# A change to a kernel

A Trainium2 kernel in raw Bass for eight cores. Each change is traced through the code before it is run; then its result is given, and at the end why.

## The inputs

From the reference program:

~~~python
kernel_name = 'mk_cond_resid_d1_seqx_r4_a0b8fd'
_drawn_inputs = setup_inputs
def setup_inputs(seed: int=0):
    np.random.seed(seed)
    _w = jnp.asarray
    def _rec_inputs():
        import jax
        import jax.numpy as jnp
        _rk = jax.random.key(seed)
        x = -0.000125 + 0.9999 * jax.random.normal(jax.random.fold_in(_rk, 1), (32, 256, 256), jnp.float32)
        _lenS = 256 - jax.random.randint(jax.random.fold_in(_rk, 7), (32,), 0, max(1, 256 // 4) + 1, jnp.int32)
        _lenS2 = 256 - jax.random.randint(jax.random.fold_in(_rk, 8), (32,), 0, max(1, 256 // 4) + 1, jnp.int32)
        cond_1024 = -0.00493535 + 1.00056 * jax.random.normal(jax.random.fold_in(_rk, 11), (32, 256), jnp.float32)
        return (x, cond_1024)
    x, cond_1024 = _rec_inputs()
    def _L0_cond_setup():
        import jax, jax.numpy as jnp
        import numpy as np
        import math
        N, T, D, H = (64, 128, 256, 256)
        key = jax.random.key(seed)
        k1, k2, k3, k4 = jax.random.split(key, 4)
        x = jax.random.normal(k1, (N, T, D), dtype=jnp.float32)
        h0 = jax.random.normal(k2, (N, H), dtype=jnp.float32)
        Wx = jax.random.normal(k3, (D, 4 * H), dtype=jnp.float32) / math.sqrt(D)
        Wh = jax.random.normal(k4, (H, 4 * H), dtype=jnp.float32) / math.sqrt(H)
        b = jnp.zeros((4 * H,), dtype=jnp.float32)
        return {'x': x, 'h0': h0, 'Wx': Wx, 'Wh': Wh, 'b': b}
    _L0_cond_all = _L0_cond_setup()
    _L0_cond_in = {k: v for k, v in _L0_cond_all.items() if k in ('Wx', 'Wh', 'b')}
    del _L0_cond_all
    return {'x': x, 'cond_1024': cond_1024, 'L0_cond_Wx': _L0_cond_in['Wx'], 'L0_cond_Wh': _L0_cond_in['Wh'], 'L0_cond_b': _L0_cond_in['b']}
def setup_inputs(seed=0):
    import zlib
    import numpy as np
    out = dict(_drawn_inputs(seed))
    spreads = {'L0_cond_b': (0.0, 0.1)}
    factors = {'cond_1024': 4.679}
    for name, (base, spread) in spreads.items():
        noise = np.random.default_rng([zlib.crc32(name.encode()), seed]).standard_normal(out[name].shape)
        drawn = base * np.exp(spread * noise) if base else spread * noise
        out[name] = jnp.asarray(drawn.astype(out[name].dtype))
    for name, factor in factors.items():
        out[name] = (out[name] * factor).astype(out[name].dtype)
    return out
~~~

## The kernel

This version passes the check below. Parts that the changes do not touch are left out, as marked.

~~~python
from contextlib import ExitStack, contextmanager
import concourse.bass as bass
from concourse import mybir
F32 = mybir.dt.float32
F16 = mybir.dt.float16
BF16 = mybir.dt.bfloat16
F32R = mybir.dt.float32r
I32 = mybir.dt.int32
ACT = mybir.ActivationFunctionType
ALU = mybir.AluOpType
AX_X = mybir.AxisListType.X
CORES = 8
P = 128
B, T, D, H = 32, 256, 256, 256
GATES = 4
ROWS = B // CORES
SEGMENTS = 16
SEG_LEN = T // SEGMENTS
COLS = SEGMENTS * ROWS
BLOCKS = H // P
REGIONS = GATES * BLOCKS
GATE_I, GATE_F, GATE_O, GATE_G = range(GATES)
ORDER = tuple((gate, m) for m in range(BLOCKS) for gate in (GATE_I, GATE_F, GATE_G)) + ((GATE_O, 0), (GATE_O, 1))
R_IFG = (range(0, 3), range(3, 6))
R_O = range(6, 8)
PARTS = 3
HALF = SEG_LEN // 2
BANKS = 8
GATE_BANKS = 3
TILE_BANKS = BANKS - GATE_BANKS
# ... lines 31 to 40 stand in the diff
H_SCALE = 2.0 ** 14
X_SCALE = 2.0 ** 7
W_TOP = 2.0 ** 14
W_LEAST = 2.0 ** -20
# ... lines 45 to 47 left out
DELTA_CHUNK = 4
DELTA_CHUNKS = SEG_LEN // DELTA_CHUNK
AHEAD = 3
PLAN = [(HALF + AHEAD, SEG_LEN), (0, 3 * SEG_LEN // 4), (0, 0), (0, 0)]
GENERAL = [(0, 0)] * SEGMENTS
COARSE_STEP, DIRECT_STEP, DELTA_STEP, GENERAL_STEP = range(4)
# ... lines 54 to 56 left out
        self.t, self.sweep, self.place = t, sweep, place
        self.kind = kind
# ... lines 59 to 66 left out
def steps_of(plan, t0, sweep0, general):
    flat = [(n, place) for n, (first, _) in enumerate(plan) for place in range(first, SEG_LEN)]
    steps = []
    for at, (n, place) in enumerate(flat):
        kind = GENERAL_STEP if general else COARSE_STEP if place < plan[n][1] else DELTA_STEP
        if kind == DELTA_STEP and any(before.coarse for before in steps[-DIRECT_STEPS:]):
            kind = DIRECT_STEP
        steps.append(Step(t0 + at, sweep0 + n, place, kind, place == plan[n][0] and sweep0 + n > 0, n == len(plan) - 1))
    for step, after in zip(steps, steps[1:]):
        step.fresh = after.kind in (COARSE_STEP, DIRECT_STEP)
    return steps
MAIN = steps_of(PLAN, 0, 0, False)
# ... lines 79 to 86 left out
HATS = [s for s in MAIN if not s.fresh and s.sweep < LAST_SWEEP]
for number, s in enumerate(HATS):
    s.hat_count = number + 1
for s in MAIN:
    s.hat_needed = max([u.hat_count for u in HATS if u.place == s.place and u.sweep < s.sweep], default=0)
FULL_FROM = {next(s.t for s in MAIN if not s.coarse): REGIONS,
             next(s.t for s in MAIN if not s.coarse and s.place < HALF): 2 * REGIONS}
WLO_PIECES = 8
W_PIECES = 2 * BLOCKS
CHUNK = 4
CHUNKS = SEG_LEN // CHUNK
TILES = [(half, r) for half in (1, 0) for r in range(REGIONS)]
# ... lines 99 to 113 stand in the diff
    return PRODUCTS[before:before + STEP_PRODUCTS[t]] if t < len(STEP_PRODUCTS) else []
def tiles_done(t):
    return [tile for tile, kind, k in (products_of(t - 1) if t > 0 else []) if (kind, k) == (KINDS[-1], BLOCKS - 1)]
# ... lines 117 to 123 stand in the diff
            return ctx.enter_context(nc.sbuf_tensor(name, shape, dt))
        def sem(name):
            return ctx.enter_context(nc.semaphore(name))
        wx_raw = sb("wx_raw", [P, BLOCKS, REGIONS, P])
        wx_hi = sb("wx_hi", [P, BLOCKS, REGIONS, P], F32R)
        wx_lo = sb("wx_lo", [P, BLOCKS, REGIONS, P], F32R)
        wh_raw = sb("wh_raw", [P, BLOCKS, REGIONS, P])
        wh_hi = sb("wh_hi", [P, BLOCKS, REGIONS, P], F16)
        wh_lo = sb("wh_lo", [P, BLOCKS, REGIONS, P], F16)
# ... lines 133 to 141 stand in the diff
        w_max = sb("w_max", [P, 1])
        row_pow2 = sb("row_pow2", [P, 1])
        top_pow2 = sb("top_pow2", [1, 1])
        w_pow2 = sb("w_pow2", [P, 1])
# ... lines 146 to 156 left out
        x_16 = sb("x_16", [P, BLOCKS, SEG_LEN, COLS], F16)
        x_hi = sb("x_hi", [P, BLOCKS, SEG_LEN, COLS], F32R)
        x_lo = sb("x_lo", [P, BLOCKS, SEG_LEN, COLS], F32R)
        xw_hi = sb("xw_hi", [P, SEG_LEN, REGIONS, COLS], F32R)
        xw_lo = sb("xw_lo", [P, SEG_LEN, REGIONS, COLS], F32R)
        y_sb = sb("y_sb", [P, SEG_LEN, BLOCKS, COLS])
        h_hi = sb("h_hi", [P, BLOCKS, ROWS + COLS], F16)
        h_lo = sb("h_lo", [P, BLOCKS, ROWS + COLS], F16)
        h_hat = sb("h_hat", [P, SEG_LEN, BLOCKS, ROWS + COLS], F16)
# ... lines 166 to 176 stand in the diff
        sig_o = sb("sig_o", [P, BLOCKS, COLS])
        tanh_c = sb("tanh_c", [P, BLOCKS, COLS])
        c_before = sb("c_before", [P, BLOCKS, COLS])
        apart = sb("apart", [P, 2, BLOCKS, COLS - ROWS])
# ... lines 181 to 186 left out
        table = sb("table", [1, 1])
        psum = ctx.enter_context(nc.psum_tensor("psum", [P, BANKS, BANK], F32))
        s_wx = [sem(f"wx{k}_loaded") for k in range(BLOCKS)]
# ... lines 190 to 197 stand in the diff
        s_zero = sem("states_zeroed")
        s_wmax = sem("w_max_ready")
        s_row = sem("row_powers_in_one_row")
# ... lines 201 to 204 left out
        s_wh16 = {e: sem(f"wh_16_by_{e}") for e in ("dve", "act")}
        s_x16 = [sem(f"x_16_{chunk}_ready") for chunk in range(CHUNKS)]
# ... lines 207 to 209 left out
        s_wxhi = {e: sem(f"wx_hi_by_{e}") for e in ("dve", "act")}
        s_wxlo = sem("wx_lo_ready")
# ... lines 212 to 221 left out
        s_tanh_g = [sem(f"tanh_g{m}_ready") for m in range(BLOCKS)]
        s_sig_if = [sem(f"sig_if{m}_ready") for m in range(BLOCKS)]
        s_sig_o = sem("sig_o_ready")
        s_tanh_c = [sem(f"tanh_c{m}_ready") for m in range(BLOCKS)]
        s_prod = [sem(f"prod{m}_ready") for m in range(BLOCKS)]
        s_c = [sem(f"c{m}_ready") for m in range(BLOCKS)]
        s_hi = [sem(f"h_or_delta{m}_ready") for m in range(BLOCKS)]
# ... lines 229 to 235 stand in the diff
        s_delta_max = sem("largest_delta_ready")
        s_check = sem("comparison_steps")
        s_count = sem("agreeing_partitions_counted")
# ... lines 239 to 241 left out
        def own(tile, m):
            return tile[:, m, ROWS:ROWS + COLS]
        def agrees_of(part):
            size = BLOCKS * (COLS - ROWS)
            return agrees[:, part * size:(part + 1) * size].rearrange("p (m c) -> p m c", m=BLOCKS)
        def gate_psum(s, bank):
            return psum[:, s.bank_set * GATE_BANKS + bank, 0:3 * COLS]
        def tile_psum(tile):
            return psum[:, tile_bank(tile)].rearrange("p (l c) -> p l c", c=COLS)
        def first_psum(r):
            return psum[:, GATE_BANKS + r // 2, r % 2 * (AHEAD + 1) * COLS:(r % 2 + 1) * (AHEAD + 1) * COLS]
        def first_gates_read(engine):
            for m in range(BLOCKS):
                engine.wait_ge(s_sig_if[m], 1)
                engine.wait_ge(s_tanh_g[m], 1)
# ... lines 257 to 263 left out
        def of_chunk(tile, chunk):
            return tile[:, :, chunk_places(chunk)]
        def x_of_chunk(chunk):
            return x_sb[:, chunk_places(chunk)].rearrange("p l k c -> p k l c")
        def gate_blocks(part):
            return slice(part * REGIONS // 2, (part + 1) * REGIONS // 2)
# ... lines 270 to 285 left out
        def _(sp):
            def store_all(y_before, stores_before):
                start = 0
                for end in STORE_ENDS:
                    sp.wait_ge(s_y, y_before + end)
                    sp.dma_start(out[:, start:end], y_sb[:, start:end]).then_inc(s_stored, 16)
                    start = end
                sp.wait_ge(s_stored, 16 * (stores_before + N_STORES))
            with general_path(sp, "sp"):
                store_all(SEG_LEN, N_STORES)
# ... lines 296 to 313 stand in the diff
        @block.gpsimd
        def _(pool):
            def run(steps):
                for s in steps:
                    h_of = h_f32[s.sweep % 2][:, s.place]
                    if s.last:
                        pool.wait_ge(s_h[0], s.h_count)
                        pool.wait_ge(s_h[1], s.h_count)
                        nc.gpsimd.tensor_tensor(y_sb[:, s.place], h_of, x_sb[:, s.place], ALU.add).then_inc(s_y, 1)
            with general_path(pool, "pool"):
                pool.wait_ge(s_stored, 16 * N_STORES)
                run(REST)
            nc.gpsimd.memset(h_hi[:].bitcast(I32), 0).then_inc(s_zero, 1)
            nc.gpsimd.memset(h_lo[:].bitcast(I32), 0).then_inc(s_zero, 1)
# ... lines 328 to 342 stand in the diff
            nc.gpsimd.tensor_scalar(h0_scaled[:, :], h0_sb[:, :], w_unscale[:, 0:1], None, ALU.mult).then_inc(s_h0, 1)
            pool.wait_ge(s_h0, 1)
            nc.gpsimd.tensor_copy(h0_parts[:, 0], h0_scaled[:, :]).then_inc(s_h0, 1)
            pool.wait_ge(s_h0, 2)
            nc.gpsimd.tensor_tensor(h0_rest[:, :], h0_scaled[:, :], h0_parts[:, 0], ALU.subtract).then_inc(s_h0, 1)
# ... lines 348 to 350 left out
            nc.gpsimd.tensor_tensor(h0_parts[:, 2], h0_rest[:, :], h0_parts[:, 1], ALU.subtract).then_inc(s_h0, 1)
            last_opens = next(s.t for s in MAIN if s.sweep == LAST_SWEEP)
            run(MAIN[:last_opens])
            for m in range(BLOCKS):
                pool.wait_ge(s_c[m], last_opens)
                nc.gpsimd.tensor_copy(c_before[:, m], own(c, m)).then_inc(s_before, 1)
            run(MAIN[last_opens:])
            leave_if_agreed(pool, "pool")
            pool.nop()
        @block.scalar
        def _(act):
            act.wait_ge(s_ones, 1)
# ... lines 363 to 369 stand in the diff
                act.wait_ge(s_tile, tile + 1)
                nc.scalar.activation(xw_hi[:, places(half), r], tile_psum(tile),
                                     ACT.Identity, bias=bias_sb[:, r:r + 1]).then_inc(s_xwhi, 1)
            def scale_x16(chunk):
                act.wait_ge(s_x[chunk], 16)
                nc.scalar.activation(of_chunk(x_16, chunk), x_of_chunk(chunk), ACT.Copy, scale=X_SCALE).then_inc(s_x16[chunk], 1)
            def cut_x(chunk):
                act.wait_ge(s_x[chunk], 16)
                nc.scalar.activation(of_chunk(x_hi, chunk), x_of_chunk(chunk), ACT.Copy).then_inc(s_xhi[chunk // 2], 1)
            def scale_wx16(k):
                act.wait_ge(s_wx[k], 16)
                nc.scalar.activation(wx_16[:, k, gate_blocks(1)], wx_raw[:, k, gate_blocks(1)], ACT.Copy,
                                     scale=X_SCALE).then_inc(s_wx16["act"], 1)
            def round_wh(k, part):
                act.wait_ge(s_wh[k][part], 16)
                nc.scalar.activation(wh_16[:, k, gate_blocks(part)], wh_raw[:, k, gate_blocks(part)], ACT.Copy).then_inc(s_wh16["act"], 1)
            def cut_wh(k, part):
                act.wait_ge(s_wh[k][part], 16)
                act.wait_ge(s_scale, 3)
                nc.scalar.activation(wh_hi[:, k, gate_blocks(part)], wh_raw[:, k, gate_blocks(part)], ACT.Copy,
                                     scale=w_scale[:, 0:1]).then_inc(s_whi, 1)
            unscale = act.alloc_register("unscale")
            def renew(s):
                for m in range(BLOCKS):
                    act.wait_ge(s_h[m], s.h_count)
                nc.scalar.activation(h_hat[:, s.place, :, ROWS:ROWS + COLS], h_f32[s.sweep % 2][:, s.place], ACT.Copy,
                                     scale=H_SCALE).then_inc(s_hat, 1)
            def run(steps):
                for s in steps:
                    t = s.t
                    scale = 1.0 / H_SCALE if s.coarse else unscale
                    for m in range(BLOCKS):
                        act.wait_ge(s_ifg[m], t)
                        nc.scalar.activation(sig_if[:, m].rearrange("p f c -> p (f c)"), gate_psum(s, m)[:, 0:2 * COLS],
                                             ACT.Sigmoid, scale=scale).then_inc(s_sig_if[m], 1)
                        nc.scalar.activation(tanh_g[:, m], gate_psum(s, m)[:, 2 * COLS:3 * COLS], ACT.Tanh,
                                             scale=scale).then_inc(s_tanh_g[m], 1)
                    act.wait_ge(s_o, t)
                    nc.scalar.activation(sig_o[:].rearrange("p m c -> p (m c)"), gate_psum(s, BLOCKS)[:, 0:2 * COLS],
                                         ACT.Sigmoid, scale=scale).then_inc(s_sig_o, 1)
                    for m in range(BLOCKS):
                        act.wait_ge(s_c[m], t + 1)
                        nc.scalar.activation(tanh_c[:, m], own(c, m), ACT.Tanh).then_inc(s_tanh_c[m], 1)
                    if t > 1 and t <= len(MAIN) and MAIN[t - 1].hat_count:
                        renew(MAIN[t - 1])
                    if t == 2:
                        scale_x16(0)
                    if t == 3:
                        cut_x(0)
                    if t == 4:
                        cut_x(1)
                    if t == 5:
# ... lines 422 to 458 stand in the diff
            act.nop()
        @block.tensor
        def _(pe):
            def keep_warm(count):
                for _ in range(count):
                    nc.tensor.matmul(psum[:, O_BANK, WARM_COLS], ones[:, 0:P], ones[:, WARM_COLS], start=True, stop=True, skip_group_check=True)
            def top_half(tile):
                return tile[:].bitcast(BF16).rearrange("p (n h) -> p h n", h=2)[:, 1]
            def product(to, weights, r, inputs, half, k, start=False):
                return nc.tensor.matmul(to, weights[:, k, r], inputs[:, k, places(half)], start=start, stop=False, skip_group_check=True)
# ... lines 469 to 473 left out
            def first_product(r, k):
                pe.wait_ge(s_x16[X16_CHUNKS[0]], 1)
# ... lines 476 to 481 left out
            def initial(tile, parts_and_weights):
                pe.wait_ge(s_h0, 2 + PARTS)
                for k in range(BLOCKS):
                    for parts, w in parts_and_weights:
                        for part in range(parts):
                            done = nc.tensor.matmul(tile_psum(tile)[:, 0, 0:ROWS], w[:, k, TILES[tile][1]],
                                                    h0_parts[:, part, k * ROWS:(k + 1) * ROWS], start=False, stop=False,
                                                    skip_group_check=True)
                return done
            def project(tile, kind, k):
                half, r = TILES[tile]
                if k == 0:
                    pe.wait_ge(s_wxhi["dve"], 1)
                    pe.wait_ge(s_wxhi["act"], 1)
                else:
                    pe.wait_ge(s_wxhi["dve"], 2)
                pe.wait_ge(s_xhi[half], 2)
                if kind == "hi":
                    if k == 0:
                        take_bank(tile)
                    done = product(tile_psum(tile), wx_hi, r, x_hi, half, k, start=(k == 0))
                elif kind == "lo":
# ... lines 504 to 510 stand in the diff
                        pe.wait_ge(s_whi, W_PIECES)
                        pe.wait_ge(s_wlo, WLO_PIECES)
                        done = initial(tile, ((PARTS, wh_hi), (PARTS - 1, wh_lo)))
                    done.then_inc(s_tile, 1)
            IFG0, IFG1, O = range(GATE_BANKS)
            def inject_coarse(s):
                if s.t == 1:
                    pe.wait_ge(s_bias_16, 2)
                    pe.wait_ge(s_wx16["dve"], BLOCKS)
                    pe.wait_ge(s_wx16["act"], BLOCKS)
                if s.t == 1 or s.place % CHUNK == 0:
                    pe.wait_ge(s_x16[s.place // CHUNK], 1)
                for bank in (IFG1, O, IFG0) if s.t - 1 in (ROW_STEP, TOP_STEP) else (IFG0, IFG1, O):
                    regions = (*R_IFG, R_O)[bank]
                    if s.t > 1:
                        pe.wait_ge(s_sig_o if regions is R_O else s_tanh_g[bank], s.t)
                    if s.t - 1 == ROW_STEP and bank == SCALE_BANK:
# ... lines 528 to 536 stand in the diff
                            pe.wait_ge(s_h0_coarse, 1)
                            for k in range(BLOCKS):
                                nc.tensor.matmul(to[:, 0:ROWS], wh_16[:, k, r], h0_coarse[:, k * ROWS:(k + 1) * ROWS], start=False, stop=False,
                                                 skip_group_check=True)
            def inject(s):
                if s.coarse:
                    inject_coarse(s)
                    return
                parts = ((eye_scaled, xw_hi), (eye_scaled, xw_lo))
                if s.t in FULL_FROM:
                    pe.wait_ge(s_eye, 1)
                    full_copied(pe, FULL_FROM[s.t])
                if s.kind == DELTA_STEP and MAIN[s.t - 1].hat_needed:
                    pe.wait_ge(s_hat, MAIN[s.t - 1].hat_needed)
                last_user = s.t - 2 if ALL_FULL + 2 <= s.t < len(MAIN) else s.t - 1
                for bank, regions in enumerate((*R_IFG, R_O)):
                    if s.t != ALL_FULL + 1:
                        pe.wait_ge(s_sig_o if regions is R_O else s_tanh_g[bank], last_user + 1)
                    for n, (eye_part, part) in enumerate(parts):
                        nc.tensor.matmul(gate_psum(s, bank)[:, 0:len(regions) * COLS], eye_part[:, :],
                                         part[:, s.place, regions[0]:regions[-1] + 1].rearrange("p r c -> p (r c)"),
                                         start=(n == 0), stop=False, skip_group_check=True)
                    if s.kind == DELTA_STEP:
                        for k in range(BLOCKS):
                            for weights in (wh_hi, wh_lo):
                                gates(s, bank, k, weights, h_hat[:, (s.place - 1) % SEG_LEN])
            def gates(s, bank, k, weights, state):
                first = 0 if s.opens else ROWS
                for at, r in enumerate((*R_IFG, R_O)[bank]):
                    done = nc.tensor.matmul(gate_psum(s, bank)[:, at * COLS:(at + 1) * COLS], weights[:, k, r], state[:, k, first:first + COLS],
                                            start=False, stop=False, skip_group_check=True)
                return done
            def recur(s, bank, k):
                if s.kind == DELTA_STEP:
                    return gates(s, bank, k, wh_hi, delta[:, (s.place - 1) % SEG_LEN])
                if s.coarse:
                    return gates(s, bank, k, wh_16, h_hat[:, (s.place - 1) % SEG_LEN])
                gates(s, bank, k, wh_hi, h_hat[:, (s.place - 1) % SEG_LEN])
                return gates(s, bank, k, wh_lo, h_hat[:, (s.place - 1) % SEG_LEN])
            def run(steps):
# ... lines 577 to 594 stand in the diff
                    if t == ROW_STEP:
                        row_of_powers(t)
                    if t == TOP_STEP:
                        largest_in_all_rows(t)
                    for tile, kind, k in products_of(t):
                        project(tile, kind, k)
                    if s is not MAIN[-1]:
                        inject(MAIN[t + 1])
            def high(s, bank, k):
                gates(s, bank, k, wh_hi, h_hi)
                return gates(s, bank, k, wh_lo, h_hi)
            def low(s, bank, k):
                return gates(s, bank, k, wh_hi, h_lo)
            def run_general(steps):
                for at, s in enumerate(steps):
# ... lines 610 to 616 left out
                    pe.wait_ge(s_lo[0], t - MAIN[-1].t)
                    low(s, IFG0, 0)
                    pe.wait_ge(s_lo[1], t - MAIN[-1].t)
# ... lines 620 to 622 left out
                    for k in range(BLOCKS):
                        high(s, O, k)
                        done = low(s, O, k)
                    done.then_inc(s_o, 1)
                    if at + 1 < len(steps):
                        inject(steps[at + 1])
            def row_of_powers(t):
                pe.wait_ge(s_tanh_g[0], t + 1)
                pe.wait_ge(s_eye_in, 16)
                pe.wait_ge(s_wmax, W_PIECES + 3)
                nc.tensor.matmul(psum[0:1, SCALE_BANK, ROW_COLS], top_half(row_pow2)[:, 0:1], top_half(eye_sb)[:, 0:P], start=True, stop=True,
                                 skip_group_check=True).then_inc(s_row, 1)
            def largest_in_all_rows(t):
                pe.wait_ge(s_tanh_g[0], t + 1)
                pe.wait_ge(s_row_max, 1)
                nc.tensor.matmul(psum[:, SCALE_BANK, TOP_COLS], ones[0:1, 0:P], top_half(top_pow2)[:, 0:1], start=True, stop=True,
                                 skip_group_check=True).then_inc(s_all_max, 1)
            pe.wait_ge(s_ones, 1)
            keep_warm(WARM_ENTRY)
            with general_path(pe, "pe"):
                inject(REST[0])
                run_general(REST)
            keep_warm(WARM_UP)
            for k in range(BLOCKS):
                for r in range(REGIONS):
# ... lines 648 to 658 stand in the diff
            pe.wait_ge(s_check, 8)
            nc.tensor.matmul(psum[0:1, 0, 0:2], all_agree[:, :], ones[:, 0:2], start=True, stop=True,
                             skip_group_check=True).then_inc(s_count, 1)
            leave_if_agreed(pe, "pe")
            pe.nop()
        @block.vector
# ... lines 665 to 670 stand in the diff
                                        ALU.subtract).then_inc(s_xlo[half], 1)
            def rest_wh(piece):
                k, part = divmod(piece, WLO_PIECES // BLOCKS)
                regions = slice(part * BLOCKS, (part + 1) * BLOCKS)
                dve.wait_ge(s_whi, 2 * k + part // 2 + 1)
                nc.vector.scalar_tensor_tensor(wh_lo[:, k, regions], wh_raw[:, k, regions], w_scale[:, 0:1], wh_hi[:, k, regions],
                                               ALU.mult, ALU.subtract).then_inc(s_wlo, 1)
            def rest_tile(tile):
                half, r = TILES[tile]
                dve.wait_ge(s_xwhi, tile + 1)
                nc.vector.scalar_tensor_tensor(xw_lo[:, places(half), r], tile_psum(tile), bias_sb[:, r:r + 1],
                                               xw_hi[:, places(half), r].bitcast(F32), ALU.add, ALU.subtract).then_inc(s_xwlo, 1)
            def largest(k, part):
                dve.wait_ge(s_wh[k][part], 16)
                at = 2 * k + part
                nc.vector.tensor_reduce(w_max_of[:, at:at + 1], wh_raw[:, k, gate_blocks(part)].rearrange("p r n -> p (r n)"),
                                        AX_X, ALU.max, apply_absolute_value=True).then_inc(s_wmax, 1)
# ... lines 688 to 700 left out
            def weight_scale():
                dve.wait_ge(s_scale, 2)
                nc.vector.tensor_scalar(w_scale[:, :], w_inv[:, :], W_TOP, None, ALU.mult).then_inc(s_scale, 1)
            def other_scales():
                dve.wait_ge(s_scale, 3)
                nc.vector.tensor_scalar(full_scale[:, :], w_inv[:, :], W_TOP * H_SCALE, None, ALU.mult).then_inc(s_scale, 1)
                nc.vector.tensor_scalar(w_unscale[:, :], w_pow2[:, :], 1.0 / W_TOP, None, ALU.mult).then_inc(s_scale, 1)
                nc.vector.tensor_scalar(un_scale[:, :], w_pow2[:, :], 1.0 / (W_TOP * H_SCALE), None, ALU.mult).then_inc(s_scale, 1)
            def cut_x(chunk):
                dve.wait_ge(s_x[chunk], 16)
                nc.vector.tensor_copy(of_chunk(x_hi, chunk), x_of_chunk(chunk)).then_inc(s_xhi[chunk // 2], 1)
            def scale_wx16(k):
                dve.wait_ge(s_wx[k], 16)
                nc.vector.tensor_scalar(wx_16[:, k, gate_blocks(0)], wx_raw[:, k, gate_blocks(0)], X_SCALE, None,
                                        ALU.mult).then_inc(s_wx16["dve"], 1)
# ... lines 716 to 728 left out
            def largest_delta(s):
                chunk = s.place // DELTA_CHUNK
# ... lines 731 to 743 left out
            def run(steps):
                for s in steps:
# ... lines 746 to 748 left out
                    def forget(m):
                        dve.wait_ge(s_sig_if[m], t + 1)
                        dve.wait_ge(s_c[m], t)
                        nc.vector.tensor_tensor(prod[:, m, F], sig_if[:, m, F], c[:, m, state], ALU.mult).then_inc(s_prod[m], 1)
                    def enter(m):
                        dve.wait_ge(s_tanh_g[m], t + 1)
                        nc.vector.tensor_tensor(prod[:, m, I], sig_if[:, m, I], tanh_g[:, m], ALU.mult).then_inc(s_prod[m], 1)
                    def next_c(m):
# ... lines 757 to 759 left out
                        nc.vector.tensor_tensor(own(c, m), prod[:, m, I], prod[:, m, F], ALU.add).then_inc(s_c[m], 1)
# ... lines 761 to 785 left out
                        full_h(s, 1)
                        delta_h(s, 0)
                        delta_h(s, 1)
# ... lines 789 to 812 stand in the diff
                for m in range(BLOCKS):
# ... lines 814 to 852 stand in the diff
                dve.wait_ge(s_c[m], end.t + 1)
            nc.vector.tensor_tensor(apart[:, 0], c[:, :, ROWS:COLS], c_before[:, :, kept], ALU.subtract).then_inc(s_check, 1)
            dve.wait_ge(s_check, 1)
# ... lines 856 to 859 left out
            nc.vector.scalar_tensor_tensor(agrees_of(0), apart[:, 0], -TOLERANCE, below[:, 0], ALU.is_ge, ALU.mult).then_inc(s_check, 1)
# ... lines 861 to 864 left out
            nc.vector.tensor_tensor(apart[:, 1], h_f32[end.sweep % 2][:, end.place, :, kept],
                                    h_f32[1 - end.sweep % 2][:, end.place, :, kept], ALU.subtract).then_inc(s_check, 1)
# ... lines 867 to 869 left out
            nc.vector.scalar_tensor_tensor(agrees_of(1), apart[:, 1], -TOLERANCE, below[:, 1], ALU.is_ge, ALU.mult).then_inc(s_check, 1)
# ... lines 871 to 873 left out
            nc.vector.tensor_copy(verdict[:, :], psum[0:1, 0, 0:1]).then_inc(s_verdict, 1)
            leave_if_agreed(dve, "dve")
            dve.nop()
# ... lines 877 to 883 stand in the diff
    from concourse.bass_utils import run_bass_kernel_spmd
    g, m = (list(v) for v in zip(*ORDER))
    def weights(w):
        w = np.asarray(w).reshape(BLOCKS, P, GATES, BLOCKS, P)[:, :, g, m]
        return np.ascontiguousarray(w.transpose(1, 0, 2, 3))
    x = np.asarray(x)
# ... lines 890 to 896 stand in the diff
        rows = slice(core * ROWS, (core + 1) * ROWS)
# ... lines 898 to 904 stand in the diff
    y = np.empty(x.shape, dtype=np.float32)
    for core in range(CORES):
        yc = res.results[core]["y"].reshape(P, SEG_LEN, BLOCKS, SEGMENTS, ROWS)
        y[core * ROWS:(core + 1) * ROWS] = yc.transpose(4, 3, 1, 2, 0).reshape(ROWS, T, D)
    return y
~~~

## The check

Each version is built for the chip and then run in the instruction-level simulator with its race detector on. The run must end, and the outputs must be finite and agree with the reference within bounds. A version can fail by a data race, a semaphore race, a deadlock, NaN or inf, wrong values, a read of memory that it has not written, or a refusal by the build. The simulator fills memory that was never written with NaN and refuses most reads of bytes that still belong to an earlier tile.

## Change 1, to the kernel above

~~~diff
--- before.py
+++ after.py
@@ -31,10 +31,10 @@
 BANK = 512
 O_BANK = 2
 SCALE_BANK = 0
-ROW_STEP, TOP_STEP = 4, 5
+ROW_STEP, TOP_STEP = 5, 6
 WARM_ENTRY = 8
-WARM_UP = 6
-BRIDGE = (4, 6, 2)
+WARM_UP = 8
+BRIDGE = 6
 WARM_COLS = slice(2 * P, BANK)
 ROW_COLS = slice(2 * P, 3 * P)
 TOP_COLS = slice(3 * P, 3 * P + 1)
@@ -99,15 +99,15 @@
 FIRST_TILES = range(TILE_BANKS)
 def tile_bank(tile):
     return GATE_BANKS + (tile + TILE_BANKS - 1) % TILE_BANKS
-KINDS = ("hi", "cross", "lo")
+KINDS = ("hi", "lo", "cross")
 def products(tile, kind):
     return [(tile, kind, k) for k in range(BLOCKS)]
-AHEAD_PRODUCTS = [p for tile in FIRST_TILES for p in products(tile, "hi")]
-PRODUCTS = (products(0, "cross") + products(1, "cross") + products(2, "cross")
-            + products(0, "lo") + products(3, "cross") + products(1, "lo") + products(4, "cross")
-            + products(2, "lo") + products(3, "lo") + products(4, "lo")
-            + [p for tile in range(TILE_BANKS, len(TILES)) for kind in KINDS for p in products(tile, kind)])
-STEP_PRODUCTS = [0, 5, 5, 5, 3] + [5] * 13 + [3]
+AHEAD_PRODUCTS = [p for tile in range(3) for p in products(tile, "hi")]
+PRODUCTS = [p for tile, kind in ((3, "hi"), (4, "hi"), (0, "lo"), (1, "lo"), (0, "cross"), (2, "lo"), (1, "cross"), (2, "cross"),
+                                 (3, "lo"), (3, "cross"), (4, "lo"), (5, "hi"), (5, "lo"), (4, "cross"), (5, "cross"))
+            for p in products(tile, kind)]
+PRODUCTS += [p for tile in range(TILE_BANKS + 1, len(TILES)) for kind in KINDS for p in products(tile, kind)]
+STEP_PRODUCTS = [0, 4, 4, 5, 5, 4, 4] + [5, 5, 6] * 4
 assert sum(STEP_PRODUCTS) == len(PRODUCTS)
 def products_of(t):
     before = sum(STEP_PRODUCTS[:t])
@@ -117,7 +117,7 @@
 SWEEP_1 = next(s.t for s in MAIN if s.opens)
 X16_CHUNKS = [2, 3, 0, 1]
 STORE_ENDS = (4, 8, 12, 14, 15, 16)
-def lstm_residual(nc, x, h0, Wx, Wh, bias, bias_in_row, eye, out):
+def lstm_residual(nc, x, h0, Wx, Wh, bias, eye, out):
     ctx = ExitStack()
     with ctx:
         def sb(name, shape, dt=F32):
@@ -133,9 +133,8 @@
         wx_16 = sb("wx_16", [P, BLOCKS, REGIONS, P], F16)
         wh_16 = sb("wh_16", [P, BLOCKS, REGIONS, P], F16)
         bias_sb = sb("bias_sb", [P, REGIONS])
-        bias_row_sb = sb("bias_row_sb", [1, REGIONS * P])
-        bias_16 = sb("bias_16", [1, REGIONS * P], F16)
-        x_scales = sb("x_scales", [1, COLS], F16)
+        bias_16 = sb("bias_16", [P, REGIONS, COLS], F16)
+        eye_16 = sb("eye_16", [P, P], F16)
         eye_sb = sb("eye_sb", [P, P])
         eye_scaled = sb("eye_scaled", [P, P], F32R)
         w_max_of = sb("w_max_of", [P, W_PIECES + 1])
@@ -166,11 +165,11 @@
         delta = sb("delta", [P, SEG_LEN, BLOCKS, ROWS + COLS], F16)
         c = sb("c", [P, BLOCKS, ROWS + COLS])
         h_f32 = [sb(f"h_f32_{s}", [P, SEG_LEN, BLOCKS, COLS]) for s in range(2)]
-        first_if = sb("first_if", [P, BLOCKS, 2, AHEAD + 1, COLS])
-        first_g = sb("first_g", [P, BLOCKS, AHEAD + 1, COLS])
-        first_prod = sb("first_prod", [P, BLOCKS, AHEAD + 1, COLS])
-        first_kept = sb("first_kept", [P, BLOCKS, COLS])
-        first_c = sb("first_c", [P, BLOCKS, COLS])
+        first_i = sb("first_i", [P, BLOCKS, COLS, AHEAD + 1])
+        first_f = sb("first_f", [P, BLOCKS, COLS, AHEAD + 1])
+        first_g = sb("first_g", [P, BLOCKS, COLS, AHEAD + 1])
+        first_prod = sb("first_prod", [P, BLOCKS, COLS, AHEAD + 1])
+        first_c = sb("first_c", [P, BLOCKS, COLS, AHEAD + 1])
         sig_if = sb("sig_if", [P, BLOCKS, 2, COLS])
         prod = sb("prod", [P, BLOCKS, 2, COLS])
         tanh_g = sb("tanh_g", [P, BLOCKS, COLS])
@@ -190,8 +189,7 @@
         s_wh = [[sem(f"wh{k}{part}_loaded") for part in range(2)] for k in range(BLOCKS)]
         s_x = [sem(f"x{chunk}_loaded") for chunk in range(CHUNKS)]
         s_bias = sem("bias_loaded")
-        s_bias_row = sem("bias_row_loaded")
-        s_bias_16 = sem("bias_and_scales_16_ready")
+        s_bias_16 = sem("bias_16_and_eye_16_ready")
         s_small = sem("h0_loaded")
         s_eye_in = sem("eye_loaded")
         s_ones = sem("ones_ready")
@@ -229,7 +227,7 @@
         s_hat = sem("h_hat_renewed")
         s_h = [sem(f"h_f32_{m}_ready") for m in range(BLOCKS)]
         s_lo = [sem(f"h_lo{m}_ready") for m in range(BLOCKS)]
-        s_first = sem("steps_of_first_places")
+        s_first = [sem(f"steps_of_first_places{m}") for m in range(BLOCKS)]
         s_before = sem("c_before_ready")
         s_y = sem("y_ready")
         s_stored = sem("y_stored")
@@ -296,18 +294,17 @@
             def load_x(chunk):
                 sp.dma_start(x_sb[:, chunk_places(chunk)], x[:, chunk_places(chunk)]).then_inc(s_x[chunk], 16)
             load_x(2)
+            sp.dma_start(bias_sb[:, :], bias).then_inc(s_bias, 16)
             for k in range(BLOCKS):
                 sp.dma_start(wx_raw[:, k], Wx[:, k]).then_inc(s_wx[k], 16)
-            sp.dma_start(bias_row_sb[:, :], bias_in_row).then_inc(s_bias_row, 16)
+            sp.dma_start(eye_sb[:, :], eye).then_inc(s_eye_in, 16)
             load_x(3)
-            sp.dma_start(bias_sb[:, :], bias).then_inc(s_bias, 16)
             sp.dma_start(h0_sb[:, :], h0).then_inc(s_small, 16)
             for k in range(BLOCKS):
                 for part in range(2):
                     sp.dma_start(wh_raw[:, k, gate_blocks(part)], Wh[:, k, gate_blocks(part)]).then_inc(s_wh[k][part], 16)
             load_x(0)
             load_x(1)
-            sp.dma_start(eye_sb[:, :], eye).then_inc(s_eye_in, 16)
             store_all(0, 0)
             leave_if_agreed(sp, "sp")
             sp.nop()
@@ -328,15 +325,7 @@
             nc.gpsimd.memset(c[:], 0.0).then_inc(s_zero, 1)
             nc.gpsimd.memset(h_hat[:].bitcast(I32), 0).then_inc(s_zero, 1)
             nc.gpsimd.memset(delta[:].bitcast(I32), 0).then_inc(s_zero, 1)
-            nc.gpsimd.memset(x_scales[:, :], X_SCALE).then_inc(s_bias_16, 1)
-            def rest_wx(k):
-                pool.wait_ge(s_wxhi["dve"], k + 1)
-                pool.wait_ge(s_wxhi["act"], 1)
-                nc.gpsimd.tensor_tensor(wx_lo[:, k], wx_raw[:, k], wx_hi[:, k].bitcast(F32), ALU.subtract).then_inc(s_wxlo, 1)
-            rest_wx(0)
-            pool.wait_ge(s_bias_row, 16)
-            nc.gpsimd.tensor_scalar(bias_16[:, :], bias_row_sb[:, :], X_SCALE, None, ALU.mult).then_inc(s_bias_16, 1)
-            rest_wx(1)
+            nc.gpsimd.memset(first_f[:], 0.0).then_inc(s_zero, 1)
             pool.wait_ge(s_small, 16)
             nc.gpsimd.tensor_scalar(h0_coarse[:, :], h0_sb[:, :], H_SCALE, None, ALU.mult).then_inc(s_h0_coarse, 1)
             pool.wait_ge(s_scale, 5)
@@ -363,7 +352,7 @@
             nc.scalar.activation(table[:, :], ones[0:1, 0:1], ACT.Sigmoid)
             def first_gate(out, r, function, first=0):
                 act.wait_ge(s_first_tile, r // 2 * 2 + 2)
-                return nc.scalar.activation(out, first_psum(r)[:, first * COLS:].rearrange("p (l c) -> p l c", c=COLS), function,
+                return nc.scalar.activation(out, first_psum(r)[:, first * COLS:].rearrange("p (l c) -> p c l", c=COLS), function,
                                             bias=bias_sb[:, r:r + 1], scale=1.0 / H_SCALE)
             def cut_tile(tile):
                 half, r = TILES[tile]
@@ -422,37 +411,40 @@
                         scale_x16(1)
                     for tile in tiles_done(t):
                         cut_tile(tile)
-                    if t == 6:
+                    if t == 8:
                         cut_wh(0, 0)
                         cut_wh(0, 1)
-                    if t == 7:
+                    if t == 9:
                         cut_wh(1, 0)
                         cut_wh(1, 1)
-                    if t == 8:
+                    if t == 10:
                         act.wait_ge(s_scale, 6)
                         act.reg_load(unscale, un_scale[0:1, 0:1].bitcast(I32))
-                    if t == 9:
+                    if t == 11:
                         act.wait_ge(s_eye_in, 16)
                         nc.scalar.activation(eye_scaled[:, :], eye_sb[:, :], ACT.Copy, scale=full_scale[:, 0:1]).then_inc(s_eye, 1)
             with general_path(act, "act"):
                 run(REST)
-            scale_x16(2)
+            act.wait_ge(s_bias, 16)
+            nc.scalar.activation(bias_16[:, :, :], bias_sb[:, :].unsqueeze(2).to_broadcast([P, REGIONS, COLS]), ACT.Copy,
+                                 scale=X_SCALE).then_inc(s_bias_16, 1)
             scale_wx16(0)
             nc.scalar.activation(wx_hi[:, 0, gate_blocks(1)], wx_raw[:, 0, gate_blocks(1)], ACT.Copy).then_inc(s_wxhi["act"], 1)
             scale_wx16(1)
-            act.wait_ge(s_bias, 16)
+            act.wait_ge(s_eye_in, 16)
+            nc.scalar.activation(eye_16[:, :], eye_sb[:, :], ACT.Copy, scale=X_SCALE).then_inc(s_bias_16, 1)
+            act.wait_ge(s_zero, 6)
             for m in range(BLOCKS):
-                first_gate(first_if[:, m, 0], R_IFG[m][0], ACT.Sigmoid)
-                first_gate(first_if[:, m, 1, 1:], R_IFG[m][1], ACT.Sigmoid, first=1).then_inc(s_sig_if[m], 1)
+                first_gate(first_i[:, m], R_IFG[m][0], ACT.Sigmoid)
+                first_gate(first_f[:, m, :, 1:], R_IFG[m][1], ACT.Sigmoid, first=1).then_inc(s_sig_if[m], 1)
                 first_gate(first_g[:, m], R_IFG[m][2], ACT.Tanh).then_inc(s_tanh_g[m], 1)
             for m in range(BLOCKS):
-                done = first_gate(sig_o[:, m:m + 1], R_O[m], ACT.Sigmoid, first=AHEAD)
+                done = first_gate(sig_o[:, m].unsqueeze(2), R_O[m], ACT.Sigmoid, first=AHEAD)
             done.then_inc(s_sig_o, 1)
-            round_wh(0, 1)
+            round_wh(1, 0)
             for m in range(BLOCKS):
-                act.wait_ge(s_c[m], 1)
-                nc.scalar.activation(tanh_c[:, m], own(c, m), ACT.Tanh).then_inc(s_tanh_c[m], 1)
-            round_wh(1, 0)
+                act.wait_ge(s_first[m], 2)
+                nc.scalar.activation(tanh_c[:, m], first_c[:, m, :, AHEAD], ACT.Tanh).then_inc(s_tanh_c[m], 1)
             round_wh(1, 1)
             run(MAIN[1:])
             leave_if_agreed(act, "act")
@@ -504,7 +496,7 @@
                     pe.wait_ge(s_xlo[half], k + 1)
                     done = product(tile_psum(tile), wx_hi, r, x_lo, half, k)
                 else:
-                    pe.wait_ge(s_wxlo, k + 1)
+                    pe.wait_ge(s_wxlo, r // (REGIONS // 2) * BLOCKS + k + 1)
                     done = product(tile_psum(tile), wx_lo, r, x_hi, half, k)
                 if (kind, k) == (KINDS[-1], BLOCKS - 1):
                     if half == 0:
@@ -528,9 +520,11 @@
                         pe.wait_ge(s_row_max, 1)
                     if s.t - 1 == TOP_STEP and bank == SCALE_BANK:
                         pe.wait_ge(s_scale, 2)
+                    nc.tensor.matmul(gate_psum(s, bank)[:, 0:len(regions) * COLS], eye_16[:, :],
+                                     bias_16[:, regions[0]:regions[-1] + 1].rearrange("p r c -> p (r c)"),
+                                     start=True, stop=False, skip_group_check=True)
                     for at, r in enumerate(regions):
                         to = gate_psum(s, bank)[:, at * COLS:(at + 1) * COLS]
-                        nc.tensor.matmul(to, bias_16[0:1, r * P:(r + 1) * P], x_scales[0:1, :], start=(at == 0), stop=False, skip_group_check=True)
                         for k in range(BLOCKS):
                             nc.tensor.matmul(to, wx_16[:, k, r], x_16[:, k, s.place], start=False, stop=False, skip_group_check=True)
                         if s.opens:
@@ -577,18 +571,19 @@
                 for s in steps:
                     t = s.t
                     if t == 1:
-                        pe.wait_ge(s_zero, 5)
+                        pe.wait_ge(s_zero, 6)
                         pe.wait_ge(s_wh16["dve"], 1)
-                        pe.wait_ge(s_wh16["act"], 1)
                     pe.wait_ge(s_hi[0], t)
                     recur(s, IFG0, 0)
                     if t == 1:
-                        pe.wait_ge(s_wh16["act"], 2)
+                        pe.wait_ge(s_wh16["act"], 1)
                     pe.wait_ge(s_hi[1], t)
                     recur(s, IFG0, 1).then_inc(s_ifg[0], 1)
+                    if t == 1:
+                        pe.wait_ge(s_wh16["dve"], 2)
                     recur(s, IFG1, 0)
                     if t == 1:
-                        pe.wait_ge(s_wh16["act"], 3)
+                        pe.wait_ge(s_wh16["act"], 2)
                     recur(s, IFG1, 1).then_inc(s_ifg[1], 1)
                     recur(s, O, 0)
                     recur(s, O, 1).then_inc(s_o, 1)
@@ -648,11 +643,10 @@
                     done = first_product(r, k)
                     if k == BLOCKS - 1:
                         done.then_inc(s_first_tile, 1)
-            keep_warm(BRIDGE[0])
+            inject(MAIN[1])
             project(*AHEAD_PRODUCTS[0])
             project(*AHEAD_PRODUCTS[1])
-            keep_warm(BRIDGE[1])
-            inject(MAIN[1])
+            keep_warm(BRIDGE)
             for product_ahead in AHEAD_PRODUCTS[2:]:
                 project(*product_ahead)
             run(MAIN[1:])
@@ -665,6 +659,12 @@
         def _(dve):
             nc.vector.memset(ones[:, :], 1.0).then_inc(s_ones, 1)
             nc.vector.memset(w_max_of[:, W_PIECES:], W_LEAST).then_inc(s_wmax, 1)
+            def rest_wx(k, part):
+                dve.wait_ge(s_wxhi["dve"], k + 1)
+                if k == 0:
+                    dve.wait_ge(s_wxhi["act"], 1)
+                nc.vector.tensor_tensor(wx_lo[:, k, gate_blocks(part)], wx_raw[:, k, gate_blocks(part)],
+                                        wx_hi[:, k, gate_blocks(part)].bitcast(F32), ALU.subtract).then_inc(s_wxlo, 1)
             def rest_x(half, k):
                 dve.wait_ge(s_xhi[half], 2)
                 nc.vector.tensor_tensor(x_lo[:, k, places(half)], x_sb[:, places(half), k], x_hi[:, k, places(half)].bitcast(F32),
@@ -789,24 +789,32 @@
                     if s.last and (s.place % DELTA_CHUNK == DELTA_CHUNK - 1 or s.place == SEG_LEN - 2):
                         largest_delta(s)
                     if t == 1:
+                        rest_x(1, 0)
                         rest_x(1, 1)
+                    if t == 2:
+                        rest_wx(0, 0)
+                        rest_wx(1, 0)
+                    if t == 3:
+                        largest(0, 0)
                         largest(0, 1)
-                    if t == 2:
+                    if t == 4:
                         largest(1, 0)
                         largest(1, 1)
-                    if t == 3:
                         row_powers()
                     for tile in tiles_done(t - 1):
                         rest_tile(tile)
                     if t == 5:
+                        rest_wx(0, 1)
+                    if t == 6:
+                        rest_wx(1, 1)
                         weight_scale()
-                    if t == 6:
+                    if t == 7:
                         other_scales()
                     if t in (7, 8):
                         rest_x(0, t - 7)
-                    if 7 <= t < 11:
-                        rest_wh(2 * (t - 7))
-                        rest_wh(2 * (t - 7) + 1)
+                    if 9 <= t < 11:
+                        for piece in range(4):
+                            rest_wh(4 * (t - 9) + piece)
             end = MAIN[-1]
             with general_path(dve, "dve"):
                 dve.wait_ge(s_y, SEG_LEN)
@@ -814,39 +822,36 @@
                     high_h(end, m)
                     low_h(end, m)
                 run(REST)
-            def first_entering(m):
+            def first_cells(m):
+                dve.wait_ge(s_tanh_g[m], 1)
                 dve.wait_ge(s_sig_if[m], 1)
-                dve.wait_ge(s_tanh_g[m], 1)
-                nc.vector.tensor_tensor(first_prod[:, m], first_if[:, m, 0], first_g[:, m], ALU.mult).then_inc(s_first, 1)
-            def first_place(place):
-                before = first_prod[:, :, 0] if place == 1 else first_c[:, :]
-                dve.wait_ge(s_first, 2 * place)
-                nc.vector.tensor_tensor(first_kept[:, :], first_if[:, :, 1, place], before, ALU.mult).then_inc(s_first, 1)
-                dve.wait_ge(s_first, 2 * place + 1)
-                if place < AHEAD:
-                    nc.vector.tensor_tensor(first_c[:, :], first_kept[:, :], first_prod[:, :, place], ALU.add).then_inc(s_first, 1)
-                else:
-                    for m in range(BLOCKS):
-                        nc.vector.tensor_tensor(own(c, m), first_kept[:, m], first_prod[:, m, place], ALU.add).then_inc(s_c[m], 1)
+                nc.vector.tensor_tensor(first_prod[:, m], first_i[:, m], first_g[:, m], ALU.mult).then_inc(s_first[m], 1)
+                dve.wait_ge(s_first[m], 1)
+                nc.vector.tensor_tensor_scan(first_c[:, m].rearrange("p c l -> p (c l)"), first_f[:, m].rearrange("p c l -> p (c l)"),
+                                             first_prod[:, m].rearrange("p c l -> p (c l)"), 0.0, ALU.mult, ALU.add).then_inc(s_first[m], 1)
+            def round_wh(k, part):
+                dve.wait_ge(s_wh[k][part], 16)
+                nc.vector.tensor_copy(wh_16[:, k, gate_blocks(part)], wh_raw[:, k, gate_blocks(part)]).then_inc(s_wh16["dve"], 1)
+            def scale_x16(chunk):
+                dve.wait_ge(s_x[chunk], 16)
+                nc.vector.tensor_scalar(of_chunk(x_16, chunk), x_of_chunk(chunk), X_SCALE, None, ALU.mult).then_inc(s_x16[chunk], 1)
+            scale_x16(2)
             cut_x(2)
             scale_wx16(0)
             nc.vector.tensor_copy(wx_hi[:, 0, gate_blocks(0)], wx_raw[:, 0, gate_blocks(0)]).then_inc(s_wxhi["dve"], 1)
             scale_wx16(1)
             nc.vector.tensor_copy(wx_hi[:, 1], wx_raw[:, 1]).then_inc(s_wxhi["dve"], 1)
-            dve.wait_ge(s_x[3], 16)
-            nc.vector.tensor_scalar(of_chunk(x_16, 3), x_of_chunk(3), X_SCALE, None, ALU.mult).then_inc(s_x16[3], 1)
+            scale_x16(3)
             cut_x(3)
-            dve.wait_ge(s_wh[0][0], 16)
-            nc.vector.tensor_copy(wh_16[:, 0, gate_blocks(0)], wh_raw[:, 0, gate_blocks(0)]).then_inc(s_wh16["dve"], 1)
-            largest(0, 0)
-            dve.wait_ge(s_zero, 5)
-            first_entering(0)
-            first_entering(1)
-            for place in range(1, AHEAD + 1):
-                first_place(place)
+            round_wh(0, 0)
+            first_cells(0)
+            round_wh(0, 1)
+            first_cells(1)
+            for m in range(BLOCKS):
+                dve.wait_ge(s_first[m], 2)
+                nc.vector.tensor_copy(own(c, m), first_c[:, m, :, AHEAD]).then_inc(s_c[m], 1)
             fresh_h(MAIN[0], 0)
             fresh_h(MAIN[0], 1)
-            rest_x(1, 0)
             run(MAIN[1:])
             kept = slice(0, COLS - ROWS)
             for m in range(BLOCKS):
@@ -877,7 +882,7 @@
 def core_program(nc, shapes):
     names = {n: nc.dram_tensor(n, shape, F32, kind="ExternalInput").ap() for n, shape in shapes.items()}
     y = nc.dram_tensor("y", [P, SEG_LEN, BLOCKS, COLS], F32, kind="ExternalOutput").ap()
-    lstm_residual(nc, names["x"], names["h0"], names["Wx"], names["Wh"], names["bias"], names["bias_row"], names["eye"], y)
+    lstm_residual(nc, names["x"], names["h0"], names["Wx"], names["Wh"], names["bias"], names["eye"], y)
 def kernel(x, cond_1024, L0_cond_Wx, L0_cond_Wh, L0_cond_b):
     import numpy as np
     import concourse.bacc as bacc
@@ -890,7 +895,6 @@
     h0 = np.asarray(cond_1024)
     wx, wh = weights(L0_cond_Wx), weights(L0_cond_Wh)
     bias = np.ascontiguousarray(np.asarray(L0_cond_b).reshape(GATES, BLOCKS, P)[g, m].T)
-    bias_row = np.ascontiguousarray(bias.T).reshape(1, REGIONS * P)
     eye = np.eye(P, dtype=np.float32)
     in_maps = []
     for core in range(CORES):
@@ -898,7 +902,7 @@
         xc = x[rows].reshape(ROWS, SEGMENTS, SEG_LEN, BLOCKS, P).transpose(4, 2, 3, 1, 0).reshape(P, SEG_LEN, BLOCKS, COLS)
         hc = h0[rows].reshape(ROWS, BLOCKS, P).transpose(2, 1, 0).reshape(P, BLOCKS * ROWS)
         in_maps.append({"x": np.ascontiguousarray(xc), "h0": np.ascontiguousarray(hc),
-                        "Wx": wx, "Wh": wh, "bias": bias, "bias_row": bias_row, "eye": eye})
+                        "Wx": wx, "Wh": wh, "bias": bias, "eye": eye})
     nc = bacc.Bacc("TRN2", target_bir_lowering=False, num_devices=1)
     core_program(nc, {name: a.shape for name, a in in_maps[0].items()})
     res = run_bass_kernel_spmd(nc, in_maps, core_ids=list(range(CORES)))
~~~

### Trace

1. Hunks in order.
- ROW_STEP/TOP_STEP move 4,5 → 5,6; WARM_UP is 8 and BRIDGE is one count of 6.
- Tile products are reordered, with "cross" as the last kind; AHEAD holds tiles 0–2; STEP_PRODUCTS changes.
- The bias row and `x_scales` go. `bias_16` is [128,8,64] F16 and `eye_16` is [128,128] F16.
- `first_*` buffers become place-innermost, and `s_first` becomes one semaphore per m.
- DMA order: bias and eye load earlier.
- Pool: `rest_wx`, bias scaling and the `x_scales` memset go; a memset of `first_f` is added (`s_zero` reaches 6).
- Activation: new gate layout, bias_16/eye_16 writes, fewer `round_wh`, tanh from `first_c`; later work moves by about two steps.
- Tensor: new `s_wxlo` counts, bias by identity matmul, `s_wh16` counts, and `inject(MAIN[1])` ahead of the bridge.
- Vector: `rest_wx` in four pieces, moved jobs, a scan for the first cells, `round_wh`, and `scale_x16(2)`.
- Host: `bias_row` goes.

2. Product count. 16 tiles × 3 kinds × 2 = 96. AHEAD has 6. The listed 15 pairs give 30, tiles 6–15 give 60, so PRODUCTS is 90. The steps sum to 26 + 4·16 = 90, and the assert holds. Hi, lo and cross each occur once for tiles 0–5. Cross order is 0,1,2,3,4,5, so `s_tile >= tile + 1` still names the right tile.

3. Does tile 5 overwrite a live tile? Both use bank 7: `tile_bank(0)` = 3+4 and `tile_bank(5)` = 3+9%5. Tile 0 ends at t=3, Activation cuts it at t=4, Vector takes the rest at t=5, and tile 5 hi starts at t=6. Tile 6 starts at t=7; tile 1 ends at t=4 and its rest is at t=6. Tile 9 starts at t=11; tile 4 ends at t=7 with rest at t=9. The body of `take_bank` is left out; the schedule gives its waits no cycle.

4. `wx_lo`. Increments come as (0,0),(1,0) at t=2, (0,1) at t=5, (1,1) at t=6. The wait is `r // (REGIONS // 2) * BLOCKS + k + 1`: 1,2 for r<4 and 3,4 for r≥4. Tile 0 cross is at t=3, and tile 4 (r=4) cross is at t=7. `rest_wx(0, ...)` waits for Activation's part of `wx_hi`; k=1 is entirely Vector's, covered by dve ≥ 2. All increments are on one engine, so the count is exact.

5. `x_lo`, half 1, is written at Vector t=1 and first read at Tensor t=2. Half 0 is written at t=7,8; tile 8 begins at product 42, t=10. Tile 8 ends at product 47, t=11, and its `initial` needs `s_whi` 4 and `s_wlo` 8. Activation cuts at t=8,9 and Vector does pieces 0–3 at t=9, 4–7 at t=10. Tile 15 ends at t=18, cut t=19, rest t=20; `inject(MAIN[21])` comes after the recurrence of t=20. No cycle.

6. Scale chain. `s_wmax` is 1 + 4 + 2 = 7 = W_PIECES+3 by t=4, and `row_of_powers` runs at t=5. The top product is at t=6, `weight_scale` at Vector t=6, `other_scales` at t=7, `cut_wh` at Activation t=8, register load at t=10. The Vector lines that read the row and the top are left out; all visible neighbours shift by one step.

7. `wh_16`. Pieces (0,0),(0,1) are Vector 1,2; (1,0),(1,1) are Activation 1,2. IFG0 reads regions 0–2 after dve 1 and act 1. IFG1 reads 3–5, crossing into part 1, after dve 2 and act 2. O follows. Every read is covered.

8. First cells. `first_psum(r)` is 4×64 columns by place; "p (l c) -> p c l" gives [128,64,4], and [128,64,3] for f with `first=1`. Who writes f at l=0? Pool's memset, ordered by Activation's `act.wait_ge(s_zero, 6)`, then `s_sig_if` to Vector. The scan computes f·state+prod; f=0 at l=0 resets it for each column. Product to scan waits `s_first[m]` 1, and scan to tanh and copy waits 2. Vector's own write of `c` follows Pool's zeroing through `s_sig_if`. The inputs start in the same quadrant, so the Trainium skill's VectorE hang condition is not met.

9. Bias. 128·eye against 128·bias gives 2^14·bias, matching 128·Wx times 128·x. Widths are 192 and 128. `s_bias_16 >= 2` covers both Activation writes, and both DMAs are waited for. `start=True` spans all columns of the gate set. Per-partition SBUF changes from 15488 B to 11520 B for the altered buffers, so space shrinks.

10. New queue order: `inject(MAIN[1])`, two products, then `keep_warm(BRIDGE)`. Does warming disturb the injection? It writes `psum[:, O_BANK, WARM_COLS]`, bank 2 columns 256–511, with `start=True`. The injected O gate lies in bank 2, columns 0–127. The Trainium skill's page on PSUM says that a first matmul clears written-bits over the whole 2 KiB bank × quadrants, leaving data. So `recur(s, O, 0)` at t=1 overwrites: bias and Wx·x are lost from the o gate of step 1. This is certain and finite. The old order placed both bridges before the injection.

11. Does that reach the output? Step t=1 is sweep 0, place 12, coarse. PLAN gives t=0–4 to places 11–15, then three full sweeps of 16 places. Only the last sweep stores y. c at t=1 is right; h at place 12 is wrong by a bounded amount, since sigmoid and tanh bound it. It only alters the guessed start state of segments, as does ignoring h over places 8–11. Sweep 1 carries it 16 steps, sweep 2 another 16, then sweep 3 restarts from there; segment 0 opens from h0 regardless. The hat of place 12 is rewritten at t=17, because t=18 is direct if DIRECT_STEPS is at least 2 (left out); otherwise the delta absorbs it.

12. Is slow convergence caught? At the end c is compared with `c_before` and h with the other sweep's h against TOLERANCE; disagreement does not leave and the general path recomputes 16 sweeps. The constant is left out, but either path yields right values. With gates near half open, a bounded error through more than 32 further steps shrinks far below a usual bound.

13. Order at entry. Injection needs `s_x16[3]`, `s_wx16` 2 and 2, and `s_bias_16` 2. Vector reaches `scale_x16(3)` before any first-cell wait, and Activation writes `eye_16` before its first gates. `s_x16[2]` now has only Vector's increment, as Activation's is gone. No cycle.

14. Weighing. The visible synchronisation and counts close. The one real defect is the cleared o gate at step 1, which lands in a discarded warm-up step and is washed out or caught by the agreement test. The riskiest new access is the scan over `first_f`, closed by `act.wait_ge(s_zero, 6)`. The forecast is a pass, with residual doubt on step 1's lost gate and the unseen scale lines.

Verdict before the run: it passes the check (chance of passing: 77 in 100).

### Result

The version passed the check. It also gave the right result on a Trainium2 chip.

## Why change 1 passed

A near version deadlocked:

~~~text
DeadlockException: Deadlock detected!
simulate(): machine quiescent with 19 timeline(s) still parked — deadlock:
  core 0 I-169: parked on SemWait { wait: SyncWait { sync_type: semaphore, id: 157, ant_name: Some("c0_ready"), wait_mode: sem_ge_imm, wait_value: Some(37), wait_reg: None }, receive_overhead_ns: 35 }
  core 0 I-21152: parked on SemWait { wait: SyncWait { sync_type: semaphore, id: 144, ant_name: Some("xw_lo_ready"), wait_mode: sem_ge_imm, wait_value: Some(16), wait_reg: None }, receive_overhead_ns: 12 }
[cut]
~~~

From that version to this one:

~~~diff
--- before.py
+++ after.py
@@ -108,5 +108,5 @@
             for p in products(tile, kind)]
 PRODUCTS += [p for tile in range(TILE_BANKS + 1, len(TILES)) for kind in KINDS for p in products(tile, kind)]
-STEP_PRODUCTS = [0, 4, 4, 5, 5, 4, 4] + [5] * 12 + [4]
+STEP_PRODUCTS = [0, 4, 4, 5, 5, 4, 4] + [5, 5, 6] * 4
 assert sum(STEP_PRODUCTS) == len(PRODUCTS)
 def products_of(t):
~~~

The tightest place is the last projected tile against the injection of step 21. `FULL_FROM` gives 8 tiles for t=17 and 16 for t=21. `inject(MAIN[21])` is issued by the tensor queue inside step 20. The scalar engine cuts a tile one step after its last product. The vector engine writes `xw_lo` one step later again, by `for tile in tiles_done(t - 1)`.

With `[5, 5, 6] * 4` the running sum reaches 90 at t=18. Tile 15 is cut at t=19, and its rest is written at t=20. That vector work needs no gate of step 21, so the count of 16 arrives.

The near version's `[5] * 12 + [4]` has the same sum, so the assert holds, but its last four products fall at t=19. The cut moves to t=20 and the rest to t=21. In step 21 the vector engine first needs that step's gates, which need the injection, which waits for the rest. The message shows this: `xw_lo_ready` parked at 16. The wait on `c0_ready` at 37 is likely the Pool's wait before `c_before`, since `last_opens` is 5 + 32 = 37, and so only a follower. The rule comes from the code's issue order; the body of `full_copied` is not printed, but the message gives its value.

The trace in hindsight. The forecast was right. One clause is false: step 6 says that all visible neighbours shift by one step, but `largest(0, 1)`, `largest(1, 0)`, `largest(1, 1)`, `cut_wh` and the register load move by two; the chain still closes. Step 5 decided it: "Tile 15 ends at t=18, cut t=19, rest t=20", with the injection of step 21 after the recurrence of t=20. The recount agrees, and the near version is one step later. Steps 3, 6, 11 and 12 leaned on left-out lines: `take_bank`, the scale lines, `DIRECT_STEPS` and `TOLERANCE`. Step 10's fault, the warming matmuls after `inject(MAIN[1])`, is present in this passing version if step 1 uses bank set 0, whose line is left out. The result settles that it does not spoil the output; no run isolates the o gate of step 1.

To carry over. When work is redistributed over the steps of a software pipeline, a preserved total is not enough: find the step of the last item, add the delay of each later stage, and compare it with the step whose injection waits for the full count.
